# A change to a kernel

A Trainium2 kernel in raw Bass. Each change is traced through the code before it is run; then its result is given, and at the end why.

## The inputs

From the reference program:

~~~python
kernel_name = 'mk_cond_resid_d2_seqx_r2_b19722'
_drawn_inputs = setup_inputs
def setup_inputs(seed: int=0):
    np.random.seed(seed)
    _w = jnp.asarray
    def _rec_inputs():
        import jax
        import jax.numpy as jnp
        _rk = jax.random.key(seed)
        x = -0.000125 + 0.9999 * jax.random.normal(jax.random.fold_in(_rk, 1), (8, 512, 2048), jnp.float32)
        _lenS = 512 - jax.random.randint(jax.random.fold_in(_rk, 7), (8,), 0, max(1, 512 // 4) + 1, jnp.int32)
        _lenS2 = 512 - jax.random.randint(jax.random.fold_in(_rk, 8), (8,), 0, max(1, 512 // 4) + 1, jnp.int32)
        itok_B_3_7 = jax.random.randint(jax.random.fold_in(_rk, 11), (8,), 3, 8, jnp.int32)
        itok_B_0_23 = jax.random.randint(jax.random.fold_in(_rk, 12), (8,), 0, 24, jnp.int32)
        return (x, itok_B_3_7, itok_B_0_23)
    x, itok_B_3_7, itok_B_0_23 = _rec_inputs()
    def _L0_cond_setup():
        import jax, jax.numpy as jnp
        import numpy as np
        MAX_LORAS, OUT, IN = (8, 2048, 2048)
        B, S = (4, 1024)
        key = jax.random.key(seed)
        k1, k2, k3 = jax.random.split(key, 3)
        x = jax.random.normal(k1, (B, S, IN), dtype=jnp.float32)
        weight = jax.random.normal(k2, (MAX_LORAS, OUT, IN), dtype=jnp.float32) * 0.02
        adapter_ids = jax.random.randint(k3, (B,), 0, MAX_LORAS, dtype=jnp.int32)
        return {'x': x, 'weight': weight, 'adapter_ids': adapter_ids}
    _L0_cond_all = _L0_cond_setup()
    _L0_cond_in = {k: v for k, v in _L0_cond_all.items() if k in ('weight',)}
    del _L0_cond_all
    def _L1_cond_setup():
        import jax, jax.numpy as jnp
        import numpy as np
        R = 16
        ALPHA = 32
        SCALING = ALPHA / R
        SLOTS = 32
        IN_F = 2048
        OUT_F = 2048
        B, T = (8, 512)
        key = jax.random.key(seed)
        k1, k2, k3, k4, k5, k6 = jax.random.split(key, 6)
        x = jax.random.normal(k1, (B, T, IN_F), dtype=jnp.float32)
        adapter_mapping = jax.random.randint(k2, (B,), 0, SLOTS, dtype=jnp.int32)
        W = jax.random.normal(k3, (OUT_F, IN_F), dtype=jnp.float32) * 0.02
        b = jax.random.normal(k4, (OUT_F,), dtype=jnp.float32) * 0.02
        lora_As = jax.random.normal(k5, (SLOTS, IN_F, R), dtype=jnp.float32) * 0.02
        lora_Bs = jax.random.normal(k6, (SLOTS, R, OUT_F), dtype=jnp.float32) * 0.02
        return {'x': x, 'adapter_mapping': adapter_mapping, 'W': W, 'b': b, 'lora_As': lora_As, 'lora_Bs': lora_Bs}
    _L1_cond_all = _L1_cond_setup()
    _L1_cond_in = {k: v for k, v in _L1_cond_all.items() if k in ('W', 'b', 'lora_As', 'lora_Bs')}
    del _L1_cond_all
    return {'x': x, 'itok_B_3_7': itok_B_3_7, 'itok_B_0_23': itok_B_0_23, 'L0_cond_weight': _L0_cond_in['weight'], 'L1_cond_W': _L1_cond_in['W'], 'L1_cond_b': _L1_cond_in['b'], 'L1_cond_lora_As': _L1_cond_in['lora_As'], 'L1_cond_lora_Bs': _L1_cond_in['lora_Bs']}
def setup_inputs(seed=0):
    import zlib
    import numpy as np
    out = dict(_drawn_inputs(seed))
    spreads = {}
    factors = {'L1_cond_b': 5.385}
    for name, (base, spread) in spreads.items():
        noise = np.random.default_rng([zlib.crc32(name.encode()), seed]).standard_normal(out[name].shape)
        drawn = base * np.exp(spread * noise) if base else spread * noise
        out[name] = jnp.asarray(drawn.astype(out[name].dtype))
    for name, factor in factors.items():
        out[name] = (out[name] * factor).astype(out[name].dtype)
    return out
~~~

## The kernel

This version passes the check below. Parts that the changes do not touch are left out, as marked.

~~~python
from contextlib import ExitStack
import concourse.bass as bass
from concourse import mybir
P = 128
F32 = mybir.dt.float32
F32R = mybir.dt.float32r
I32 = mybir.dt.int32
ALU = mybir.AluOpType
ACT = mybir.ActivationFunctionType
LORA_SCALING = 32.0 / 16.0
A_SUM = [(2, 0, ALU.subtract), (1, 3, ALU.subtract), (0, 3, ALU.add), (2, 3, ALU.add), (0, None, None),
         (0, 1, ALU.add), (3, None, None)]
# ... lines 13 to 15 left out
INTO = [((3, 1),), ((0, 1),), ((0, 1), (3, 1)), ((2, 1), (3, -1)), ((1, 1), (3, 1)), ((0, -1), (1, 1)),
        ((0, -1), (2, -1))]
FIRST = [1, 4, 3, 0]
LAST = [6, 5, 6, 4]
# ... lines 20 to 22 left out
INNER = 7
IN_X = [True, False, True, False, True, True, False]
BEGIN = [True, True, False, False, False, False, True]
INNER_INTO = [0, 3, 1, 1, 3, 2, 0]
INNER_FIRST = [0, 2, 5, 1]
INNER_LAST = [6, 3, 5, 4]
# ... lines 29 to 36 stand in the diff
    SLOTS, _, _, R = lora_a.shape
    HALF = KT // 2
    PARTS = 2
    KP = KT // PARTS
    NG = P // (2 * R)
    TILES = NB * NT
    Q = NT // 4
    OUTER = len(A_SUM)
    PER_GROUP = OUTER * INNER
# ... lines 46 to 59 stand in the diff
    def x1_stores(n):
# ... lines 61 to 66 stand in the diff
        bias_sb = ctx.enter_context(nc.sbuf_tensor("bias_sb", [P, NT], F32))
        ids_sb = ctx.enter_context(nc.sbuf_tensor("ids_sb", [1, 2, NB], I32))
        banks = [ctx.enter_context(nc.psum_tensor(f"bank{i}", [P, TOK], F32)) for i in range(8)]
# ... lines 70 to 78 stand in the diff
            x_hi = sb1("x_hi", [P, KT, TOK], F32R)
            x_lo = sb1("x_lo", [P, KT, TOK], F32R)
            w_hi.append(sb1("w_hi1", [P, KT, P], F32R))
            w_lo = [sb1(f"w_lo{s}", [P, KT, P], F32R) for s in range(2)]
            x1_raw = [sb1(f"x1_raw{s}", [P, TOK]) for s in range(2)]
            x1_hi = [sb1(f"x1_hi{s}", [P, TOK], F32R) for s in range(2)]
            x1_lo = [sb1(f"x1_lo{s}", [P, TOK], F32R) for s in range(2)]
            x1_neg = [sb1(f"x1_neg{s}", [P, TOK]) for s in range(2)]
            h_mix = sb1("h_mix", [P, TOK], F32R)
            a_raw = sb1("a_raw", [P, KT, R])
# ... lines 89 to 95 stand in the diff
            def sb2(name, shape, dt=F32):
# ... lines 97 to 102 stand in the diff
            xq.append(sb2("xq2", [P, Q, TOK]))
            xq.append(xq3)
            c3 = sb2("c3", [P, 4, Q, TOK])
            c0 = sb2("c0", [P, 4, Q, TOK])
            c2 = sb2("c2", [P, 4, Q, TOK])
            c1 = sb2("c1", [P, 4, Q, TOK])
            c_sum = [c0, c1, c2, c3]
        bank_y, bank_x = banks[0:4], banks[4:8]
        ids_loaded = sem("ids_loaded")
        bias_loaded = sem("bias_loaded")
        w_loaded = [[sem(f"w_loaded{s}_{part}") for part in range(PARTS)] for s in range(2)]
# ... lines 114 to 131 left out
        b_ready = sem("b_ready")
        h_part = sem("h_part")
# ... lines 134 to 150 stand in the diff
        xc_hi_done = sem("xc_hi_done")
        xc_ready = sem("xc_ready")
        acc_done = sem("acc_done")
# ... lines 154 to 173 stand in the diff
            sp.dma_start(ids_sb[:, 0, :], ids0).then_inc(ids_loaded, 16)
            sp.dma_start(ids_sb[:, 1, :], ids1).then_inc(ids_loaded, 16)
            for c in range(2):
                sp.dma_start(x_raw[:, c * KX:(c + 1) * KX], xT[0, c]).then_inc(x_first[c], 16)
            sp.dma_start(bias_sb[:], bias).then_inc(bias_loaded, 16)
            sp.wait_ge(ids_loaded, 32)
            for b in range(NB):
                adapter = sp.value_load(ids_sb[0:1, 0, b:b + 1], min_val=0, max_val=ADAPTERS - 1)
                for t in range(NT):
                    n = b * NT + t
                    s = n % 2
                    if n >= 2:
                        sp.wait_ge(w_ready, (n - 1) * PARTS)
                    for part in range(PARTS):
# ... lines 188 to 201 stand in the diff
                pool.dma_start(x_raw[:, c * KX:(c + 1) * KX], xT[b, c]).then_inc(x_loaded[c], 16)
            def load_a(b):
# ... lines 204 to 206 left out
            def load_b(b, half):
                if 2 * b + half > 0:
                    pool.wait_ge(b_ready, 2 * b + half)
                slot = pool.value_load(ids_sb[0:1, 1, b:b + 1], min_val=0, max_val=SLOTS - 1)
                for copy in range(P // R):
# ... lines 212 to 237 stand in the diff
                if B_SUM[o] is None:
                    source = x1s[group * 4 + B_PLAIN[o] % 2 * 2 + right,
                                 B_PLAIN[o] // 2 * HALF + row:B_PLAIN[o] // 2 * HALF + row + Q]
# ... lines 241 to 268 stand in the diff
            load_a(0)
            load_q(0)
            negatives = 0
            for b in range(NB):
                for t in range(NT):
                    n = b * NT + t
                    s = n % 2
                    quad = t // HALF * 2 + b % 4 // 2
                    pool.wait_ge(x1_sum, n + 1)
                    pool.dma_start(x1s[b, t], x1_raw[s][:]).then_inc(x1_stored[s], 16)
                    for i in BEGINS[quad]:
                        pool.dma_start(xss[b // 4, i, b % 2, t % HALF], x1_raw[s][:]).then_inc(x1_stored[s], 16)
                    for i in ADDS[quad]:
                        pool.dma_start(xss[b // 4, i, b % 2, t % HALF], x1_raw[s][:],
                                       accum_op=ALU.add).then_inc(x1_stored[s], 16)
                    for i in SUBTRACTS[quad]:
                        negatives += 1
                        pool.wait_ge(x1_neg_done, negatives)
                        pool.dma_start(xss[b // 4, i, b % 2, t % HALF], x1_neg[s][:],
# ... lines 288 to 314 stand in the diff
                        load_xq(0, 1)
# ... lines 316 to 381 stand in the diff
                s = n % 2
                act.wait_ge(w_loaded[s][part], (n // 2 + 1) * 16)
                ks = slice(part * KP, (part + 1) * KP)
                act.activation(w_hi[s][:, ks], w_raw[s][:, ks], ACT.Copy).then_inc(w_hi_done, 1)
            def x_hi_part(b, c):
# ... lines 387 to 390 left out
                act.activation(x_hi[:, c * KX:(c + 1) * KX, :], x_raw[:, c * KX:(c + 1) * KX, :],
                               ACT.Copy).then_inc(x_hi_done, 1)
            def a_hi(b):
                act.wait_ge(a_loaded, (b + 1) * 16)
                for g in range(NG):
                    act.activation(a_mix[:, :, g, 0:R], a_raw[:], ACT.Copy).then_inc(a_hi_done, 1)
# ... lines 397 to 408 stand in the diff
                act.wait_ge(x1_sum, n + 1)
                if n >= 2:
                    old_b, old_t = divmod(n - 2, NT)
# ... lines 412 to 414 left out
                        act.wait_ge(h_done, old_b + 1)
                act.activation(x1_hi[s][:], x1_raw[s][:], ACT.Copy).then_inc(x1_hi_done, 1)
# ... lines 417 to 438 stand in the diff
            for c in range(XC):
                if c % (XC // 2) == 0:
# ... lines 441 to 445 left out
            for b in range(NB):
                for t in range(NT):
                    n = b * NT + t
                    if t == NT - 1 and b < NB - 1:
# ... lines 450 to 453 left out
                    if n + 2 < TILES:
# ... lines 455 to 457 left out
                    if t == NT - 1 and b < NB - 1:
                        x_hi_part(b + 1, XC - 1)
# ... lines 460 to 484 stand in the diff
                s = n % 2
                ks = slice(part * KP, (part + 1) * KP)
                dve.wait_ge(w_hi_done, n * PARTS + part + 1)
                dve.tensor_tensor(w_lo[s][:, ks], w_raw[s][:, ks], w_hi[s][:, ks].bitcast(F32),
                                  ALU.subtract).then_inc(w_ready, 1)
            def x_lo_part(b, c):
                ks = slice(c * KX, (c + 1) * KX)
                dve.wait_ge(x_hi_done, b * XC + c + 1)
                dve.tensor_tensor(x_lo[:, ks, :], x_raw[:, ks, :], x_hi[:, ks, :].bitcast(F32),
                                  ALU.subtract).then_inc(x_ready, 1)
            def a_lo(b):
                for g in range(NG):
                    dve.wait_ge(a_hi_done, b * NG + g + 1)
                    dve.tensor_tensor(a_mix[:, :, g, R:2 * R], a_raw[:], a_mix[:, :, g, 0:R].bitcast(F32),
                                      ALU.subtract).then_inc(a_ready, 1)
            def h_lo(b):
                dve.wait_ge(h_hi_done, b + 1)
                for g in range(1, NG, 2):
                    rows = slice(g * 2 * R, (g + 1) * 2 * R)
                    dve.tensor_tensor(h_mix[rows, :], h_sum[rows, :], h_mix[rows, :].bitcast(F32),
                                      ALU.subtract).then_inc(h_ready, 1)
            def b_lo(b, half):
                dve.wait_ge(b_hi_done, 2 * b + half + 1)
# ... lines 508 to 548 stand in the diff
                ks = slice(h * (Q // SPLITS), (h + 1) * (Q // SPLITS))
                dve.wait_ge(xc_hi_done, s * SPLITS + h + 1)
                dve.tensor_tensor(xc[s % 2][:, 1, ks], xq[PLACE[s % INNER]][:, ks], xc[s % 2][:, 0, ks].bitcast(F32),
                                  ALU.subtract).then_inc(xc_ready, 1)
# ... lines 553 to 560 left out
            for b in range(NB):
                for t in range(NT):
                    n = b * NT + t
                    s = n % 2
                    if t == NT - 1 and b < NB - 1:
# ... lines 566 to 570 left out
                    dve.tensor_tensor(x1_raw[s][:], sums[s][:], x_raw[:, t, :], ALU.add).then_inc(x1_sum, 1)
                    if n + 2 < TILES:
# ... lines 573 to 575 left out
                    dve.tensor_tensor(x1_lo[s][:], x1_raw[s][:], x1_hi[s][:].bitcast(F32),
                                      ALU.subtract).then_inc(x1_ready, 1)
                    if t == NT - 1 and b < NB - 1:
                        x_lo_part(b + 1, XC - 1)
# ... lines 580 to 591 stand in the diff
            for h in range(SPLITS):
                xc_lo(1, h)
            for s in range(SEQ):
                outer, j = divmod(s, INNER)
# ... lines 596 to 602 stand in the diff
                        dve.wait_ge(acc_free, (s - 1) * Q + m + 1)
                    for quad, sign in INTO[o]:
                        tile = c_sum[quad][:, i, m]
                        if m == 0 and FIRST[quad] == o and INNER_FIRST[i] == j:
                            dve.wait_ge(c_loaded[quad][i], (group + 1) * 16)
                        if sign > 0:
                            op = dve.tensor_tensor(tile, bank[m][:], tile, ALU.add)
# ... lines 610 to 623 stand in the diff
                b, t, s = n // NT, n % NT, n % 2
                pe.wait_ge(x1_ready, n + 1)
                if t == 0:
                    pe.wait_ge(a_ready, (b + 1) * NG)
                    if b > 0:
                        pe.wait_ge(h_ready, b * (NG // 2))
                a_k = a_mix[:, t, :, :].rearrange("p q r -> p (q r)")
# ... lines 631 to 640 stand in the diff
                    s = n % 2
                    if n >= 2:
                        pe.wait_ge(x1_sum, n - 1)
                    for k in range(KT):
# ... lines 645 to 653 left out
                            mm.then_inc(tile_done, 1)
                        elif t == NT - 1 and k % KX == KX - 1:
# ... lines 656 to 670 stand in the diff
                    if s >= BANK_BEFORE[j]:
# ... lines 672 to 680 stand in the diff
                        pe.matmul(bank[m][:], w[:, 0, k, :], x[:, 0, k, :], start=(k == 0 and BEGIN[j]), stop=False,
                                  skip_group_check=not BEGIN[j])
                        pe.matmul(bank[m][:], w[:, 0, k, :], x[:, 1, k, :], start=False, stop=False,
                                  skip_group_check=not BEGIN[j])
                        mm = pe.matmul(bank[m][:], w[:, 1, k, :], x[:, 0, k, :], start=False,
                                       stop=(k == Q - 1), skip_group_check=not BEGIN[j])
# ... lines 687 to 699 stand in the diff
    from concourse.bass_utils import run_bass_kernel_spmd
# ... lines 701 to 703 left out
    arrays = {
# ... lines 705 to 708 left out
        "w1T": c(L1_cond_W.reshape(nt, P, kt, P).transpose(0, 3, 2, 1)),
# ... lines 710 to 716 left out
    yT = nc.dram_tensor("yT", (nb, nt, P, tok), F32, kind="ExternalOutput").ap()
    build(nc, *args, yT)
    r = run_bass_kernel_spmd(nc, [arrays], core_ids=[0])
    return c(r.results[0]["yT"].reshape(nb, d, tok).transpose(0, 2, 1))
~~~

## The check

Each version is built for the chip and then run in the instruction-level simulator with its race detector on. The run must end, and the outputs must be finite and agree with the reference within bounds. A version can fail by a data race, a semaphore race, a deadlock, NaN or inf, wrong values, a read of memory that it has not written, or a refusal by the build. The simulator fills memory that was never written with NaN and refuses most reads of bytes that still belong to an earlier tile.

## Change 1, to the kernel above

~~~diff
--- before.py
+++ after.py
@@ -29,8 +29,9 @@
 PLACE = [0, 0, 0, 3, 1, 0, 2]
 BANK_BEFORE = [2, 2, 2, 2, 2, 1, 3]
 HAS_SUM = [False, True, True, False, True, True, False]
-SPLIT = [0, 6, 5, 1, 4, 2, 3]
-SPLIT_AT = [(0, 1), (2, 3), (4,), (5, 6)]
+LOW_RANK = {(0, 4): 0, (0, 5): 4, (1, 4): 8, (1, 5): 12, (2, 0): 16, (2, 4): 20, (2, 5): 24, (3, 0): 28,
+            (3, 4): 32, (3, 5): 36, (4, 4): 40, (4, 5): 44, (5, 0): 48, (5, 4): 52, (5, 5): 56, (6, 0): 60}
+LOW_RANK_OF = [(3, 0), (1, 0), (1, 1), (3, 1), (0, 0), (2, 0), (2, 1), (0, 1)]
 def build(nc, xT, ids0, ids1, w0T, w1T, bias, lora_a, lora_b, yT):
     NB, XC, _, KX, TOK = xT.shape
     ADAPTERS, NT, _, KT, _ = w0T.shape
@@ -46,14 +47,16 @@
     SEQ = (NB // 4) * PER_GROUP
     UNITS = OUTER * Q
     WL = 5
-    XR = 4
+    BM = 3
     SPLITS = 2
+    LOW = 4 * Q * 4
     def scratch(name, shape):
         return nc.dram_tensor(name, shape, F32, kind="Internal").ap()
     x1s = scratch("x1s", (NB, NT, P, TOK))
     xss = scratch("xss", (NB // 4, 5, 2, HALF, P, TOK))
-    cis = scratch("cis", (NB, NT, P, TOK))
-    w1s = scratch("w1s", (PER_GROUP, Q, P, 2, Q, P))
+    w1s = scratch("w1s", (PER_GROUP, Q, P, Q, P))
+    hs = scratch("hs", (NB, P, TOK))
+    bs = scratch("bs", (NB, 2, P, HALF * P))
     def x1_writes(n):
         quad = n % NT // HALF * 2 + n // NT % 4 // 2
         return 1 + len(BEGINS[quad] + ADDS[quad] + SUBTRACTS[quad])
@@ -61,6 +64,15 @@
         return sum(x1_writes(i) for i in range(n % 2, n + 1, 2))
     def xc_sums(until):
         return sum(HAS_SUM[s % INNER] for s in range(until))
+    def low_rank_tile(s):
+        outer, j = divmod(s, INNER)
+        first = LOW_RANK.get((outer % OUTER, j))
+        return None if first is None else outer // OUTER * LOW + first
+    def low_rank_place(i):
+        group, e = divmod(i, LOW)
+        quad, right = LOW_RANK_OF[e // HALF]
+        row, m = divmod(e % HALF, Q)
+        return group * 4 + quad % 2 * 2 + right, quad // 2 * HALF + e % HALF, quad, row * 2 + right, m
     with ExitStack() as ctx:
         def sem(name):
             return ctx.enter_context(nc.semaphore(name))
@@ -70,9 +82,8 @@
         with ExitStack() as first:
             def sb1(name, shape, dt=F32):
                 return first.enter_context(nc.sbuf_tensor(name, shape, dt))
-            q_raw = [sb1(f"q_raw{i}", [P, 2, HALF, P]) for i in range(2)]
-            q_out = [sb1(f"q_out{i}", [P, 2, Q, P], F32R) for i in range(2)]
-            sb1("q_rest", [P, 1024])
+            q_raw = [sb1(f"q_raw{i}", [P, 2, HALF, P]) for i in range(3)]
+            sb1("q_rest", [P, 1920])
             x_raw = sb1("x_raw", [P, KT, TOK])
             w_raw = [sb1(f"w_raw{s}", [P, KT, P]) for s in range(2)]
             w_hi = [sb1("w_hi0", [P, KT, P], F32R)]
@@ -89,7 +100,6 @@
             a_mix = sb1("a_mix", [P, KT, NG, 2 * R], F32R)
             b_raw = sb1("b_raw", [P, HALF * P])
             b_mix = sb1("b_mix", [P, HALF * P], F32R)
-            xr = [sb1(f"xr{i}", [P, TOK]) for i in range(XR)]
         sums = banks[0:2]
         h_sum = banks[2]
         with ExitStack() as second:
@@ -97,6 +107,8 @@
                 return second.enter_context(nc.sbuf_tensor(name, shape, dt))
             wl = [sb2(f"wl{i}", [P, 2, Q, P], F32R) for i in range(WL)]
             xq = [sb2("xq0", [P, Q, TOK])]
+            hm = sb2("hm", [P, TOK], F32R)
+            bm = [sb2(f"bm{i}", [P, P], F32R) for i in range(BM)]
             xc = [sb2(f"xc{i}", [P, 2, Q, TOK], F32R) for i in range(2)]
             xq.append(sb2("xq1", [P, Q, TOK]))
             xq3 = sb2("xq3", [P, Q, TOK])
@@ -134,17 +146,19 @@
         h_done = sem("h_done")
         h_hi_done = sem("h_hi_done")
         h_ready = sem("h_ready")
-        xr_loaded = [sem(f"xr_loaded{i}") for i in range(XR)]
-        lora_done = sem("lora_done")
-        ci_done = sem("ci_done")
-        ci_stored = [sem(f"ci_stored{i}") for i in range(XR)]
-        q_loaded = [sem(f"q_loaded{i}") for i in range(2)]
+        h_stored = sem("h_stored")
+        b_stored = sem("b_stored")
+        q_loaded = [sem(f"q_loaded{i}") for i in range(3)]
         q_added = sem("q_added")
-        q_hi_done = sem("q_hi_done")
-        q_ready = sem("q_ready")
-        q_stored = [sem(f"q_stored{i}") for i in range(2)]
+        q_stored = sem("q_stored")
         xq_loaded = [sem(f"xq_loaded{i}") for i in range(4)]
         wl_loaded = [sem(f"wl_loaded{i}") for i in range(WL)]
+        wl_hi_done = sem("wl_hi_done")
+        wl_ready = sem("wl_ready")
+        hm_loaded = sem("hm_loaded")
+        bm_loaded = [sem(f"bm_loaded{i}") for i in range(BM)]
+        low_rank_done = sem("low_rank_done")
+        low_rank_added = sem("low_rank_added")
         c_loaded = [[sem(f"c_loaded{q}_{i}") for i in range(4)] for q in range(4)]
         y_stored = [[sem(f"y_stored{q}_{i}") for i in range(4)] for q in range(4)]
         term_done = sem("term_done")
@@ -154,20 +168,15 @@
         acc_free = sem("acc_free")
         def unit_quads(u):
             return [quad for quad in A_SUM[u // Q][:2] if quad is not None]
-        def q_sum_count(u):
-            return sum(len(unit_quads(i)) - 1 + 4 for i in range(u))
-        def q_load_count(u, i):
-            return sum(len(unit_quads(v)) > i for v in range(u + 1))
-        def piece(which):
-            return q_raw[0][:, which // 2, which % 2 * Q:(which % 2 + 1) * Q]
-        q_of = [0, 3, 0, 1, 2, 3, 1]
-        LORA_FROM, LORA_UNTIL = 4, 4 + NT // 2
-        def lora_tiles(b, t):
-            if b == 0 or not LORA_FROM <= t < LORA_UNTIL:
-                return []
-            return [(t - LORA_FROM) * 2 + i for i in range(2)]
-        def late_lora(s):
-            return s // INNER < 2 and s % INNER in (4, 5), s // INNER * HALF + (s % INNER - 4) * Q
+        def q_sum_count(u, step):
+            return sum(len(unit_quads(i)) - 1 + 4 for i in range(u)) + (step > 0) * (len(unit_quads(u)) - 1) + (
+                0, 0, 2, 3, 4)[step]
+        def q_load_count(u, buf):
+            return sum((v + i) % 3 == buf for v in range(u + 1) for i in range(len(unit_quads(v))))
+        def piece(u, which):
+            return q_raw[u % 3][:, which // 2, which % 2 * Q:(which % 2 + 1) * Q]
+        q_store = [[(0, 0), (6, 1), (5, 3)], [(1, 3), (4, 2)], [(2, 0)], [(3, 1)]]
+        Q_STORES = [3, 5, 6, 7]
         block = ctx.enter_context(nc.Block())
         @block.sync
         def _(sp):
@@ -188,14 +197,33 @@
                         ks = slice(part * KP, (part + 1) * KP)
                         sp.dma_start(w_raw[s][:, ks], w0T[bass.ds(adapter, 1), t, :, ks]
                                      .rearrange("a p k o -> (a p) k o")).then_inc(w_loaded[s][part], 16)
-            for i in range(2):
-                sp.wait_ge(q_stored[i], UNITS * INNER // 2 * 16)
+            def load_bm(i):
+                b, o = low_rank_place(i)[0:2]
+                sp.dma_start(bm[i % BM][:].bitcast(F32), bs[b, o // HALF, :, o % HALF * P:(o % HALF + 1) * P]
+                             ).then_inc(bm_loaded[i % BM], 16)
+            def load_hm(i):
+                sp.dma_start(hm[:].bitcast(F32), hs[low_rank_place(i)[0]]).then_inc(hm_loaded, 16)
+            sp.wait_ge(q_stored, UNITS * INNER * 16)
             for s in range(SEQ):
                 for m in range(Q):
                     n = s * Q + m
                     if n >= WL:
                         sp.wait_ge(acc_done, n - WL + 1)
-                    sp.dma_start(wl[n % WL][:].bitcast(F32), w1s[s % PER_GROUP, m]).then_inc(wl_loaded[n % WL], 16)
+                    sp.dma_start(wl[n % WL][:, 1].bitcast(F32), w1s[s % PER_GROUP, m]).then_inc(wl_loaded[n % WL], 16)
+                    if n == WL:
+                        sp.wait_ge(b_stored, NB * 2 * 16)
+                        for i in range(BM):
+                            load_bm(i)
+                        load_hm(0)
+                    old = low_rank_tile((n - WL) // Q) if n >= WL else None
+                    if old is not None:
+                        i = old + (n - WL) % Q
+                        sp.wait_ge(low_rank_done, i + 1)
+                        if i + BM < 2 * LOW:
+                            load_bm(i + BM)
+                        if (i + 1) % NT == 0 and i + 1 < 2 * LOW:
+                            sp.wait_ge(h_stored, NB * 16)
+                            load_hm(i + 1)
         @block.gpsimd
         def _(pool):
             def load_x(b, c):
@@ -212,26 +240,25 @@
                     pool.dma_start(b_raw[copy * R:(copy + 1) * R, :],
                                    lora_b[bass.ds(slot, 1), :, half * HALF * P:(half + 1) * HALF * P]
                                    .rearrange("s r n -> (s r) n")).then_inc(b_loaded, 16)
+            def store_b(b, half):
+                pool.wait_ge(b_ready, 2 * b + half + 1)
+                pool.dma_start(bs[b, half], b_mix[:].bitcast(F32)).then_inc(b_stored, 16)
+            def store_h(b):
+                pool.wait_ge(h_ready, (b + 1) * (NG // 2))
+                pool.dma_start(hs[b], h_mix[:].bitcast(F32)).then_inc(h_stored, 16)
             def load_q(u):
                 for i, quad in enumerate(unit_quads(u)):
+                    buf = (u + i) % 3
                     for row in range(2):
                         tile = quad // 2 * HALF + row * Q + u % Q
                         ks = slice(quad % 2 * HALF, quad % 2 * HALF + HALF)
-                        pool.dma_start(q_raw[i][:, row], w1T[tile, :, ks]).then_inc(q_loaded[i], 16)
-            def store_q(c):
-                u, i = divmod(c, INNER)
-                pool.wait_ge(q_ready, c + 1)
-                pool.dma_start(w1s[u // Q * INNER + SPLIT[i], u % Q], q_out[c % 2][:].bitcast(F32)
-                               ).then_inc(q_stored[c % 2], 16)
-            def load_xr(b, o):
-                i = b * NT + o
-                if i >= XR:
-                    pool.wait_ge(ci_stored[i % XR], i // XR * 16)
-                pool.dma_start(xr[i % XR][:], x1s[b, o]).then_inc(xr_loaded[i % XR], 16)
-            def store_ci(b, o):
-                i = b * NT + o
-                pool.wait_ge(ci_done, i + 1)
-                pool.dma_start(cis[b, o], xr[i % XR][:]).then_inc(ci_stored[i % XR], 16)
+                        pool.dma_start(q_raw[buf][:, row], w1T[tile, :, ks]).then_inc(q_loaded[buf], 16)
+            def store_q(u, step):
+                if step == 0:
+                    pool.wait_ge(q_loaded[u % 3], q_load_count(u, u % 3) * 2 * 16)
+                pool.wait_ge(q_added, q_sum_count(u, step + 1))
+                for j, which in q_store[step]:
+                    pool.dma_start(w1s[u // Q * INNER + j, u % Q], piece(u, which)).then_inc(q_stored, 16)
             def load_xq(outer, q):
                 group, o = divmod(outer, OUTER)
                 row, right = q // 2 * Q, q % 2
@@ -241,28 +268,34 @@
                 else:
                     source = xss[group, B_SUM[o], right, row:row + Q]
                 pool.dma_start(xq[q][:], source.rearrange("t p n -> p t n")).then_inc(xq_loaded[q], 16)
-            def add_terms(s):
-                if s >= SEQ or not HAS_SUM[s % INNER]:
-                    return
-                j, loads = s % INNER, (s // INNER + 1) * 16
-                into = xq[PLACE[j]][:]
-                if j == 1:
-                    pool.wait_ge(xq_loaded[1], loads)
-                    pool.wait_ge(xc_ready, s * SPLITS)
-                    pool.tensor_tensor(into, xq[1][:], into, ALU.subtract).then_inc(term_done, 1)
-                if j in (2, 4):
-                    pool.wait_ge(xq_loaded[3], loads)
-                    pool.wait_ge(xc_ready, s * SPLITS)
-                    pool.tensor_tensor(into, xq[3][:], into, ALU.subtract).then_inc(term_done, 1)
-                if j == 5:
-                    pool.wait_ge(xq_loaded[2], loads)
-                    pool.tensor_tensor(into, xq[2][:], into, ALU.subtract).then_inc(term_done, 1)
             def place_of(group, quad, i):
                 return group * 4 + quad % 2 * 2 + i % 2, quad // 2 * HALF + i // 2 * Q
             def load_c(group, quad, i):
                 b, t = place_of(group, quad, i)
-                pool.dma_start(c_sum[quad][:, i], cis[b, t:t + Q].rearrange("t p n -> p t n")
+                pool.dma_start(c_sum[quad][:, i], x1s[b, t:t + Q].rearrange("t p n -> p t n")
                                ).then_inc(c_loaded[quad][i], 16)
+            def wl_lo(n):
+                pool.wait_ge(wl_hi_done, n + 1)
+                w = wl[n % WL]
+                pool.tensor_tensor(w[:, 1], w[:, 1].bitcast(F32), w[:, 0].bitcast(F32), ALU.subtract
+                                   ).then_inc(wl_ready, 1)
+            def add_terms(s, h):
+                if s >= SEQ or not HAS_SUM[s % INNER]:
+                    return
+                j, loads = s % INNER, (s // INNER + 1) * 16
+                ks = slice(h * (Q // SPLITS), (h + 1) * (Q // SPLITS))
+                into = xq[PLACE[j]][:, ks]
+                if j == 1:
+                    pool.wait_ge(xq_loaded[1], loads)
+                    pool.wait_ge(xc_ready, (s - 1) * SPLITS + h + 1)
+                    pool.tensor_tensor(into, xq[1][:, ks], into, ALU.subtract).then_inc(term_done, 1)
+                if j in (2, 4):
+                    pool.wait_ge(xq_loaded[3], loads)
+                    pool.wait_ge(xc_ready, (s - 1) * SPLITS + h + 1)
+                    pool.tensor_tensor(into, xq[3][:, ks], into, ALU.subtract).then_inc(term_done, 1)
+                if j == 5:
+                    pool.wait_ge(xq_loaded[2], loads)
+                    pool.tensor_tensor(into, xq[2][:, ks], into, ALU.subtract).then_inc(term_done, 1)
             for c in range(2, XC):
                 pool.dma_start(x_raw[:, c * KX:(c + 1) * KX], xT[0, c]).then_inc(x_first[c], 16)
             pool.wait_ge(ids_loaded, 32)
@@ -288,27 +321,23 @@
                                        accum_op=ALU.add).then_inc(x1_stored[s], 16)
                     if b < NB - 1 and t % KX == KX - 1:
                         load_x(b + 1, t // KX)
-                    if b > 0 and t in (0, 4):
-                        load_b(b - 1, t // 4)
+                    if t in (0, 6):
+                        load_b(b, t // 6)
+                    if t in (4, 10):
+                        store_b(b, t // 10)
                     if t == 3 and b < NB - 1:
                         pool.wait_ge(a_ready, (b + 1) * NG)
                         load_a(b + 1)
-                    if b > 0 and t == LORA_FROM - 1:
-                        for o in range(2):
-                            load_xr(b - 1, o)
-                    for o in lora_tiles(b, t):
-                        if o + 2 < NT:
-                            load_xr(b - 1, o + 2)
-                    for o in lora_tiles(b, t):
-                        store_ci(b - 1, o)
+                    if t == 1 and b > 0:
+                        store_h(b - 1)
                     if n < UNITS * 4:
-                        for i in SPLIT_AT[n % 4]:
-                            store_q(n // 4 * INNER + i)
-                        if n % 4 == 3 and n // 4 + 1 < UNITS:
-                            load_q(n // 4 + 1)
+                        u, step = divmod(n, 4)
+                        store_q(u, step)
+                        if step == 1 and u + 1 < UNITS:
+                            pool.wait_ge(q_stored, u * INNER * 16)
+                            load_q(u + 1)
                     if n == TILES - 11:
-                        for i in range(2):
-                            pool.wait_ge(q_stored[i], UNITS * INNER // 2 * 16)
+                        pool.wait_ge(q_stored, UNITS * INNER * 16)
                         load_xq(0, 0)
                     if n == TILES - 2:
                         pool.wait_ge(w_ready, TILES * PARTS)
@@ -316,66 +345,64 @@
                         load_xq(0, 3)
                         pool.wait_ge(tile_done, TILES - 1)
                         load_xq(0, 2)
+                        for i in range(3):
+                            wl_lo(i)
             pool.wait_ge(tile_done, TILES)
             for i in (0, 3, 1, 2):
                 load_c(0, 3, i)
-            add_terms(1)
-            for i in (0, 3, 1, 2):
-                load_c(0, 0, i)
-            load_b(NB - 1, 0)
-            for o in range(XR):
-                load_xr(NB - 1, o)
-            for s in range(SEQ):
+            for h in range(SPLITS):
+                add_terms(1, h)
+            for n in range(3, SEQ * Q + 13):
+                if n < SEQ * Q:
+                    wl_lo(n)
+                s, step = divmod(n - 4, Q)
                 outer, j = divmod(s, INNER)
-                group, o = divmod(outer, OUTER)
-                if outer + 1 < SEQ // INNER and j in (3, 4, 5):
-                    pool.wait_ge(xc_ready, (s + 2) * SPLITS)
-                    for q in ((1, 3), (0,), (2,))[j - 3]:
-                        load_xq(outer + 1, q)
-                add_terms(s + 2)
-                if s == 4:
-                    load_b(NB - 1, 1)
-                late, first_tile = late_lora(s)
-                if late:
-                    for m in range(Q):
-                        store_ci(NB - 1, first_tile + m)
-                    for m in range(Q):
-                        if first_tile + m + XR < NT:
-                            load_xr(NB - 1, first_tile + m + XR)
-                if s == 2 * INNER:
-                    for i in range(XR):
-                        pool.wait_ge(ci_stored[i], TILES // XR * 16)
+                if step == 1:
+                    add_terms(s + 2, 0)
+                if step == 3 and s >= 0:
+                    add_terms(s + 2, 1)
+                    if outer < SEQ // INNER - 1 and j in (3, 4, 5):
+                        pool.wait_ge(xc_ready, (s + 2) * SPLITS)
+                        for q in ((1, 3), (0,), (2,))[j - 3]:
+                            load_xq(outer + 1, q)
+                if n == 5:
+                    for i in (0, 3, 1, 2):
+                        load_c(0, 0, i)
+                if n == 8:
+                    store_h(NB - 1)
+                    pool.wait_ge(h_stored, NB * 16)
+                    pool.wait_ge(b_stored, NB * 2 * 16)
                     for i in range(2):
                         pool.wait_ge(x1_stored[i], x1_stores(TILES - 2 + i) * 16)
-                    for quad in (2, 1):
-                        for i in (0, 3, 1, 2):
-                            load_c(0, quad, i)
-                for quad, _ in INTO[o]:
-                    i = INNER_INTO[j]
-                    if LAST[quad] == o and INNER_LAST[i] == j:
-                        b, t = place_of(group, quad, i)
-                        if group == 0:
-                            pool.wait_ge(acc_free, (s + 1) * Q)
-                            pool.dma_start(yT[b, t:t + Q].rearrange("t p n -> p t n"), c_sum[quad][:, i]
-                                           ).then_inc(y_stored[quad][i], 16)
-                if group == 1:
-                    for m in range(Q):
+                if n in (9, 13):
+                    for i in (0, 2, 1, 3):
+                        load_c(0, (1, 2)[n // 13], i)
+                if step == 1 and s >= 1:
+                    for done, load in ((s - 1, False), (s - 3, True)):
+                        if not 0 <= done < SEQ:
+                            continue
+                        done_outer, done_j = divmod(done, INNER)
+                        group, o = divmod(done_outer, OUTER)
+                        i = INNER_INTO[done_j]
                         for quad, _ in INTO[o]:
-                            i = INNER_INTO[j]
-                            if LAST[quad] == o and INNER_LAST[i] == j:
+                            if LAST[quad] == o and INNER_LAST[i] == done_j:
                                 b, t = place_of(group, quad, i)
-                                pool.wait_ge(acc_free, s * Q + m + 1)
-                                pool.dma_start(yT[b, t + m], c_sum[quad][:, i, m]).then_inc(y_stored[quad][i], 16)
-                if 2 <= s < PER_GROUP + 2:
-                    old_o, old_j = divmod(s - 2, INNER)
-                    for quad, _ in INTO[old_o]:
-                        i = INNER_INTO[old_j]
-                        if LAST[quad] == old_o and INNER_LAST[i] == old_j:
-                            pool.wait_ge(y_stored[quad][i], 16)
-                            load_c(1, quad, i)
+                                if load and group == 0:
+                                    pool.wait_ge(y_stored[quad][i], 16)
+                                    load_c(1, quad, i)
+                                if not load and done < SEQ - 1:
+                                    pool.wait_ge(acc_free, (done + 1) * Q)
+                                    pool.dma_start(yT[b, t:t + Q].rearrange("t p n -> p t n"), c_sum[quad][:, i]
+                                                   ).then_inc(y_stored[quad][i], 16)
+                                if not load and done == SEQ - 1:
+                                    for m in range(Q):
+                                        pool.wait_ge(acc_free, done * Q + m + 1)
+                                        pool.dma_start(yT[b, t + m], c_sum[quad][:, i, m]
+                                                       ).then_inc(y_stored[quad][i], 16)
             for quad in range(4):
                 for i in range(4):
-                    pool.wait_ge(y_stored[quad][i], (1 + Q) * 16)
+                    last = LAST[quad] == OUTER - 1 and INNER_LAST[i] == INNER - 1
+                    pool.wait_ge(y_stored[quad][i], (1 + (Q if last else 1)) * 16)
         @block.scalar
         def _(act):
             def w_hi_part(n, part):
@@ -397,12 +424,12 @@
             def h_hi(b):
                 act.wait_ge(h_done, b + 1)
                 if b > 0:
-                    act.wait_ge(lora_done, b * NT)
+                    act.wait_ge(h_stored, b * 16)
                 act.activation(h_mix[:], h_sum[:], ACT.Copy).then_inc(h_hi_done, 1)
             def b_hi(b, half):
                 act.wait_ge(b_loaded, (2 * b + half + 1) * 16 * (P // R))
                 if b + half > 0:
-                    act.wait_ge(lora_done, b * NT + half * HALF)
+                    act.wait_ge(b_stored, (2 * b + half) * 16)
                 act.activation(b_mix[:], b_raw[:], ACT.Copy, scale=LORA_SCALING).then_inc(b_hi_done, 1)
             def x1_hi_part(n):
                 s = n % 2
@@ -417,22 +444,18 @@
                 if n % NT >= HALF:
                     act.wait_ge(x1_stored[s], x1_stores(n - 2) * 16)
                     act.activation(x1_neg[s][:], x1_raw[s][:], ACT.Copy, scale=-1.0).then_inc(x1_neg_done, 1)
-            def q_hi(c):
-                u, i = divmod(c, INNER)
-                act.wait_ge(q_loaded[0], q_load_count(u, 0) * 2 * 16)
-                added = q_sum_count(u) + len(unit_quads(u)) - 1 + (0, 0, 0, 1, 2, 3, 4)[i]
-                if added > 0:
-                    act.wait_ge(q_added, added)
-                if c >= 2:
-                    act.wait_ge(q_stored[c % 2], c // 2 * 16)
-                act.activation(q_out[c % 2][:, 0], piece(q_of[SPLIT[i]]), ACT.Copy).then_inc(q_hi_done, 1)
+            def wl_hi(n):
+                act.wait_ge(wl_loaded[n % WL], (n // WL + 1) * 16)
+                if n >= WL:
+                    act.wait_ge(acc_done, n - WL + 1)
+                act.activation(wl[n % WL][:, 0], wl[n % WL][:, 1].bitcast(F32), ACT.Copy).then_inc(wl_hi_done, 1)
             def xc_hi(s, h):
                 ks = slice(h * (Q // SPLITS), (h + 1) * (Q // SPLITS))
                 place = PLACE[s % INNER]
                 if s >= 2:
                     act.wait_ge(acc_done, (s - 1) * Q)
                 if HAS_SUM[s % INNER]:
-                    act.wait_ge(term_done, xc_sums(s + 1))
+                    act.wait_ge(term_done, xc_sums(s) * SPLITS + h + 1)
                 else:
                     act.wait_ge(xq_loaded[place], (s // INNER + 1) * 16)
                 act.activation(xc[s % 2][:, 0, ks], xq[place][:, ks], ACT.Copy).then_inc(xc_hi_done, 1)
@@ -460,25 +483,24 @@
                     if t == 0 and b > 0:
                         h_hi(b - 1)
                         a_hi(b)
-                    if b > 0 and t in (2, 7):
-                        b_hi(b - 1, t // 7)
-                    if n < UNITS * 4:
-                        for i in SPLIT_AT[n % 4]:
-                            q_hi(n // 4 * INNER + i)
+                    if t in (2, 8):
+                        b_hi(b, t // 8)
                     if n == TILES - 4:
                         act.wait_ge(x1_sum, TILES - HALF)
                         for h in range(SPLITS):
                             xc_hi(0, h)
+                    if n == TILES - 2:
+                        for i in range(3):
+                            wl_hi(i)
             act.wait_ge(x1_sum, TILES)
-            for s in range(1, SEQ):
-                for h in range(SPLITS):
-                    xc_hi(s, h)
-                if s == 1:
+            xc_hi(1, 0)
+            for n in range(3, SEQ * Q):
+                s, m = divmod(n, Q)
+                wl_hi(n)
+                if m >= 2 and s + 1 < SEQ:
+                    xc_hi(s + 1, m - 2)
+                if n == 4:
                     h_hi(NB - 1)
-                if s == 2:
-                    b_hi(NB - 1, 0)
-                if s == INNER + 2:
-                    b_hi(NB - 1, 1)
         @block.vector
         def _(dve):
             def w_lo_part(n, part):
@@ -508,41 +530,34 @@
                 dve.scalar_tensor_tensor(out=b_mix[P // 2:P, :], in0=b_raw[P // 2:P, :], scalar=LORA_SCALING,
                                          in1=b_mix[P // 2:P, :].bitcast(F32), op0=ALU.mult,
                                          op1=ALU.subtract).then_inc(b_ready, 1)
-            def add_lora(b, o, bank):
-                i = b * NT + o
-                dve.wait_ge(lora_done, i + 1)
-                dve.wait_ge(xr_loaded[i % XR], (i // XR + 1) * 16)
-                dve.scalar_tensor_tensor(out=xr[i % XR][:], in0=bank[:], scalar=bias_sb[:, o:o + 1],
-                                         in1=xr[i % XR][:], op0=ALU.add, op1=ALU.add).then_inc(ci_done, 1)
-            def q_lo(c):
-                i = c % INNER
-                dve.wait_ge(q_hi_done, c + 1)
-                dve.tensor_tensor(q_out[c % 2][:, 1], piece(q_of[SPLIT[i]]), q_out[c % 2][:, 0].bitcast(F32),
-                                  ALU.subtract).then_inc(q_ready, 1)
-            def split_q(n):
-                u, step = divmod(n, 4)
-                c = u * INNER
+            def add_low_rank(i, bank):
+                b, o, quad, inner, m = low_rank_place(i)
+                dve.wait_ge(low_rank_done, i + 1)
+                dve.wait_ge(c_loaded[quad][inner], (i // LOW + 1) * 16)
+                tile = c_sum[quad][:, inner, m]
+                dve.scalar_tensor_tensor(out=tile, in0=bank[:], scalar=bias_sb[:, o:o + 1], in1=tile, op0=ALU.add,
+                                         op1=ALU.add).then_inc(low_rank_added, 1)
+            def sum_q(u, step):
+                a = [piece(u, which) for which in range(4)]
                 if step == 0:
-                    dve.wait_ge(q_loaded[0], q_load_count(u, 0) * 2 * 16)
+                    dve.wait_ge(q_loaded[u % 3], q_load_count(u, u % 3) * 2 * 16)
                     if len(unit_quads(u)) > 1:
-                        dve.wait_ge(q_loaded[1], q_load_count(u, 1) * 2 * 16)
-                        dve.tensor_tensor(q_raw[0][:], q_raw[0][:], q_raw[1][:], A_SUM[u // Q][2]).then_inc(q_added, 1)
-                    q_lo(c)
-                    q_lo(c + 1)
+                        other = (u + 1) % 3
+                        dve.wait_ge(q_loaded[other], q_load_count(u, other) * 2 * 16)
+                        dve.tensor_tensor(q_raw[u % 3][:], q_raw[u % 3][:], q_raw[other][:], A_SUM[u // Q][2]
+                                          ).then_inc(q_added, 1)
                 if step == 1:
-                    q_lo(c + 2)
-                    dve.wait_ge(q_ready, c + 3)
-                    dve.tensor_tensor(piece(3), piece(3), piece(2), ALU.add).then_inc(q_added, 1)
-                    q_lo(c + 3)
+                    dve.wait_ge(q_added, q_sum_count(u, 1))
+                    dve.wait_ge(q_stored, (u * INNER + Q_STORES[0]) * 16)
+                    dve.tensor_tensor(a[3], a[3], a[2], ALU.add).then_inc(q_added, 1)
+                    dve.wait_ge(q_added, q_sum_count(u, 1) + 1)
+                    dve.tensor_tensor(a[2], a[0], a[2], ALU.subtract).then_inc(q_added, 1)
                 if step == 2:
-                    dve.tensor_tensor(piece(2), piece(0), piece(2), ALU.subtract).then_inc(q_added, 1)
-                    q_lo(c + 4)
-                    dve.tensor_tensor(piece(0), piece(3), piece(0), ALU.subtract).then_inc(q_added, 1)
+                    dve.wait_ge(q_added, q_sum_count(u, 2))
+                    dve.tensor_tensor(a[0], a[3], a[0], ALU.subtract).then_inc(q_added, 1)
                 if step == 3:
-                    q_lo(c + 5)
-                    dve.wait_ge(q_added, q_sum_count(u) + len(unit_quads(u)) - 1 + 3)
-                    dve.tensor_tensor(piece(1), piece(1), piece(0), ALU.subtract).then_inc(q_added, 1)
-                    q_lo(c + 6)
+                    dve.wait_ge(q_added, q_sum_count(u, 3))
+                    dve.tensor_tensor(a[1], a[1], a[0], ALU.subtract).then_inc(q_added, 1)
             def xc_lo(s, h):
                 if s >= SEQ:
                     return
@@ -580,12 +595,10 @@
                     if t == 0 and b > 0:
                         h_lo(b - 1)
                         a_lo(b)
-                    if b > 0 and t in (2, 7):
-                        b_lo(b - 1, t // 7)
-                    for i, o in enumerate(lora_tiles(b, t)):
-                        add_lora(b - 1, o, banks[3 + i])
+                    if t in (2, 8):
+                        b_lo(b, t // 8)
                     if n < UNITS * 4:
-                        split_q(n)
+                        sum_q(n // 4, n % 4)
                     if n == TILES - 4:
                         for h in range(SPLITS):
                             xc_lo(0, h)
@@ -596,7 +609,7 @@
                 group, o = divmod(outer, OUTER)
                 i = INNER_INTO[j]
                 bank = bank_x if IN_X[j] else bank_y
-                late, first_tile = late_lora(s)
+                first_low = low_rank_tile(s)
                 for m in range(Q):
                     dve.wait_ge(acc_done, s * Q + m + 1)
                     if s > 0:
@@ -610,14 +623,13 @@
                         else:
                             op = dve.tensor_tensor(tile, tile, bank[m][:], ALU.subtract)
                     op.then_inc(acc_free, 1)
-                    if late:
-                        add_lora(NB - 1, first_tile + m, bank_y[m])
+                    if first_low is not None:
+                        dve.wait_ge(acc_free, s * Q + m + 1)
+                        add_low_rank(first_low + m, bank_y[m])
                     if s == 0 and m == 1:
                         h_lo(NB - 1)
                     if s > 0 and m in (1, 2):
                         xc_lo(s + 1, m - 1)
-                    if m == Q - 1 and s in (1, INNER + 1):
-                        b_lo(NB - 1, s // INNER)
         @block.tensor
         def _(pe):
             def add_h(n):
@@ -631,10 +643,6 @@
                 pe.matmul(h_sum[:], a_k, x1_hi[s][:], start=(t == 0), stop=False)
                 mm = pe.matmul(h_sum[:], a_k, x1_lo[s][:], start=False, stop=(t == NT - 1))
                 mm.then_inc(h_done if t == NT - 1 else h_part, 1)
-            def low_rank(b, o, bank):
-                pe.wait_ge(b_ready, 2 * b + o // HALF + 1)
-                pe.matmul(bank[:], b_mix[:, o % HALF * P:(o % HALF + 1) * P], h_mix[:], start=True,
-                          stop=True).then_inc(lora_done, 1)
             for b in range(NB):
                 for t in range(NT):
                     n = b * NT + t
@@ -656,15 +664,10 @@
                             mm.then_inc(x_free, 1)
                     if n > 0:
                         add_h(n - 1)
-                    for i, o in enumerate(lora_tiles(b, t)):
-                        if (b - 1) * NT + o >= 2:
-                            pe.wait_ge(ci_done, (b - 1) * NT + o - 1)
-                        low_rank(b - 1, o, banks[3 + i])
-            pe.wait_ge(ci_done, (NB - 1) * NT)
             for s in range(SEQ):
                 outer, j = divmod(s, INNER)
                 bank = bank_x if IN_X[j] else bank_y
-                late, first_tile = late_lora(s)
+                first_low, before = low_rank_tile(s), low_rank_tile(s - 1)
                 for m in range(Q):
                     n = s * Q + m
                     w, x = wl[n % WL], xc[s % 2]
@@ -672,9 +675,9 @@
                         pe.wait_ge(acc_free, (s - BANK_BEFORE[j]) * Q + m + 1)
                     if s == 1 and m == 0:
                         pe.wait_ge(h_ready, NB * (NG // 2))
-                    if j == 6 and outer < 2:
-                        pe.wait_ge(ci_done, (NB - 1) * NT + outer * HALF + Q + m + 1)
-                    pe.wait_ge(wl_loaded[n % WL], (n // WL + 1) * 16)
+                    if j in (1, 6) and before is not None:
+                        pe.wait_ge(low_rank_added, before + m + 1)
+                    pe.wait_ge(wl_ready, n + 1)
                     for k in range(Q):
                         if m == 0 and k % (Q // SPLITS) == 0:
                             pe.wait_ge(xc_ready, s * SPLITS + k // (Q // SPLITS) + 1)
@@ -687,13 +690,16 @@
                     mm.then_inc(acc_done, 1)
                     if n == 0:
                         add_h(TILES - 1)
-                    if late:
-                        if j == 4:
-                            pe.wait_ge(h_ready, NB * (NG // 2))
+                    if first_low is not None:
+                        i = first_low + m
+                        if j == 5:
+                            pe.wait_ge(low_rank_added, before + m + 1)
+                        elif s > 0:
                             pe.wait_ge(acc_free, (s - 1) * Q + m + 1)
-                        else:
-                            pe.wait_ge(ci_done, (NB - 1) * NT + first_tile - Q + m + 1)
-                        low_rank(NB - 1, first_tile + m, bank_y[m])
+                        pe.wait_ge(hm_loaded, (i // NT + 1) * 16)
+                        pe.wait_ge(bm_loaded[i % BM], (i // BM + 1) * 16)
+                        pe.matmul(bank_y[m][:], bm[i % BM][:], hm[:], start=True, stop=True
+                                  ).then_inc(low_rank_done, 1)
 def kernel(x, itok_B_3_7, itok_B_0_23, L0_cond_weight, L1_cond_W, L1_cond_b, L1_cond_lora_As, L1_cond_lora_Bs):
     import numpy as np
     import concourse.bacc as bacc
~~~

### Trace

1. Hunks in order.
 - Tables: `SPLIT`/`SPLIT_AT` go; `LOW_RANK` and `LOW_RANK_OF` arrive.
 - DRAM: `cis` goes, `w1s` halves, `hs` and `bs` arrive.
 - SBUF: three `q_raw`, no `q_out` or `xr`; new `hm` and `bm[3]`.
 - Semaphores: `q_stored` becomes single; `wl_hi_done`, `wl_ready`, `hm_loaded`, `bm_loaded`, `low_rank_done`, `low_rank_added` are new.
 - SP loads `wl[:,1]`, `bm`, `hm`. Pool stores pieces, `h_mix`, `b_mix`, runs `wl_lo` and half-size `add_terms`.
 - ACT runs `wl_hi`. DVE runs `sum_q` and `add_low_rank`. PE runs the low-rank matmul inside phase two.

2. Constants. x is (8,512,2048), so NB=8, NT=KT=16, TOK=512, HALF=8, Q=4, TILES=128, R=16, NG=4. PER_GROUP=49, SEQ=98, UNITS=28, LOW=4·4·4=64. `LOW_RANK` has 16 keys, starts 0 to 60 by 4, so 64 tiles per group and 128 in all, which equals NB·NT. SP's bound `2 * LOW`=128 agrees.

3. Phase-one space, bytes per partition. Old: q_raw 2·2·8·128·4=16384, q_out 2·2·4·128·4=8192, q_rest 4096, total 28672. New: q_raw 3·8192=24576, q_rest 1920·4=7680, total 32256, growth 3584. The `xr` removal gives back 4·2048=8192. Net shrink in phase one. Phase two grows by hm 2048 and bm 3·512=1536, total 3584, exactly the growth before x_raw, so xc0 starts shift alike: wl 5·4096=20480, xq0 8192, hm+bm 3584, sum 32256. xc0 thus starts where x_raw starts, and before, 28672 matched likewise. The second scope total: 32256+xc 32768+xq1, xq3, xq2 24576+c 4·32768=131072, sum 220672 bytes plus bias 64 and ids 64. Limit?

4. 220672 + bias_sb 16·4=64 + ids 2·8·4=64 =220800. The active partition is 224 KiB=229376; the Trainium skill's SBUF page gives about 208 KiB=212992 after the descriptor carveout. The old total was 217216+128=217344, also above 212992, and it passed, so the carveout is not taken in full here. Whether 220800 fits under 229376: yes, 8576 spare. An exact reserve of the builder is not printed; the xq3 position and how the scopes overlap sit in the omitted lines.

5. Overlay of phase two onto phase one. wl0..2 (0..12288) are loaded by SP after `q_stored` reaches UNITS·INNER·16, so q_raw is dead for stores. wl3, wl4 end at 20480, xq0 20480..28672, all of it inside q_raw up to 24576 and q_rest. DVE's last reads precede: each store waits `q_added`, and store step 3 waits count through step 3. The last reader of q_raw[other] is step 0. Closed. hm/bm at 28672..32256 lie in q_rest, untouched.

6. `sum_q` on unit u. A0=a[0] etc. Q_STORES[0]=3: step 0 stores pieces 0,1,3. Step 1 alters a[3], a[2] after q_stored ≥ (7u+3)·16. Can later stores fill that count? Step 1's stores wait `q_added` of step 1, which follows this wait; so only the first three count. The previous units are all counted by 7u. Step 2 writes a[0], whose store (0,0) is among the first three. Step 3 writes a[1], whose store (6,1) is too. a[3]'s step-1 store (1,3) only meets reads. a[2]'s store (4,2) likewise; a[0] (2,0) is read in step 3. Exact multiples hold.

7. `q_sum_count(u, step)` with step up to 4: tuple (0,0,2,3,4), matching added op counts 0,2,1,1 plus the pair sum. For step 0, count(u,1)=base+pair. Right. Step 1's second op waits count(u,1)+1; it reads a[0], a[2] while (4,2)'s store waits for it. Step 1's first op reads old a[2], and the second's write follows a wait. Good.

8. q buffer rotation: u uses u%3 and (u+1)%3; u+1 uses (u+1)%3 and (u+2)%3. `load_q(u+1)` runs at step 1 of unit u after `q_stored` ≥ 7u·16. Buffer (u+1)%3 is "other" for u, read by step 0's sum; pool has passed `q_added` count(u,2). Buffer (u+2)%3=(u-1)%3 held unit u-1, all stored. But is the q_stored wait a semaphore race, since u's stores are also in flight?

9. Stores of unit u (5 already issued) could fill the count for u-1's last. Wait value 7u·16, with up to 7u+5 issued. However, DVE's step 1 waited q_stored (7u+3)·16, and pool saw `q_added` count(u,2), which follows that wait. At the time of that DVE wait exactly 7u+3 stores had been issued, so all had landed. Closed for ordering. As a detector matter, the pool's wait is satisfied already by an ordered chain.

10. Values in `w1s`: j list (0,0),(6,1),(5,3),(1,3),(4,2),(2,0),(3,1). The old mapping q_of=[0,3,0,1,2,3,1] by SPLIT=[0,6,5,1,4,2,3]: j0:0, j6:1, j5:3, j1:3 new, j4:2, j2:0, j3:1. Identical, with old sums in the same order (piece 2 = 0−2 after piece 3 += 2).

11. b schedule. `load_b(b,0)` at t=0 waits `b_ready` 2b; `load_b(b,1)` at t=6 waits 2b+1. ACT `b_hi` t=2, 8; DVE `b_lo` same. Pool stores at t=4, 10. `b_hi` waits `b_stored` (2b+half)·16, one store in flight at a time. Pool issues t=6's load after b_ready, so b_raw is free. `store_b` at t=4 waits b_ready produced at DVE t=2: no cycle. ids are waited on pool. `b_lo` per call increments b_ready once; its full-width b_mix is initialised by ACT.

12. h: `store_h(b-1)` at t=1 waits `h_ready` b·2. ACT `h_hi(b)` waits `h_stored` b·16, issued at t=1 of block b+... with one in flight. For b=7: pool stores at n==8, `h_hi(7)` on ACT at n==4, `h_lo` DVE at s=0,m=1. But h_mix lies where in phase two?

13. h_mix, a_mix and b_mix lie late in phase one; phase two's c tensors overlay them. Phase-one offsets: x_raw at 32256 +32768=65024; w_raw 2·8192=81408; w_hi0 89600; a left-out line may add or place xq3; x_hi, x_lo 32768 each; w_hi1 8192, w_lo 16384; x1_raw, hi, lo, neg 16384; h_mix 2048. If nothing sits between: x_hi 89600..122368, x_lo ..155136, w_hi1 ..163328, w_lo ..179712, x1 ..196096 (raw 179712, hi 183808, lo 187904, neg 192000), h_mix ..198144, a_raw 1024 ..199168, a_mix 16·4·32·4=8192 ..207360, b_raw 4096 ..211456, b_mix ..215552.
 Phase two: xc 32256..65024, xq1 ..73216, xq3 ..81408, xq2 ..89600, c3 ..122368, c0 ..155136, c2 ..187904, c1 ..220672. So c3 equals x_hi and c0 equals x_lo; c2 covers w_hi1, w_lo, x1_raw, x1_hi; c1 covers x1_lo, neg, h_mix, a, b.

14. Loads of c3 wait `tile_done` 128: x_hi and x_lo dead. `load_c(0,0)` likewise. c1 (n==9) and c2 (n==13) follow `h_stored` 128, `b_stored` 256, `x1_stored`. h_stored 128 implies h_lo and the last add_h, so x1_hi, x1_lo, a_mix are read. b_raw was read before b_stored. x1_neg's stores are in x1_stored. Index (1,2)[n//13]: n=9 gives 1, n=13 gives 2. But n runs to SEQ·Q+12=404, so 13 occurs. Fine.

15. wl chain. SP for n≥5 waits `acc_done` n-4, then loads wl[:,1]; PE's reads finished. ACT `wl_hi` waits load and acc_done, pool `wl_lo` waits wl_hi_done, writes wl[:,1] in place. PE waits `wl_ready` n+1, which transitively includes hi. Pool's op has two SBUF inputs, legal, and F32R out. PE reads rounded hi and lo.

16. xq2, xq3 timing: `wl_lo(0..2)` at TILES-2 after load_xq(0,2), which waits tile_done 127; ACT `wl_hi(0..2)` at the same n; SP loads after q_stored. No cycle: q stores end at n=111.

17. Pool phase two deadlock check. n=3: wl_lo(3) needs wl_hi(3), on ACT after xc_hi(1,0), which needs term_done 1 from add_terms(1,0), done already. ACT n=3: s=0, m=3 → xc_hi(1,1). add_terms(1) waits xq_loaded and xc_ready h+1 from xc_lo(0). ACT n=5 needs acc_done 1. ACT n=6 calls xc_hi(2,0): acc_done 4, term_done xc_sums(2)·2+1=3. Pool's add_terms(2,0) is at step 1 of s=0, n=5: waits xq_loaded[3], xc_ready 3 = xc_lo(1,0), done by DVE before its loop. Reached. n=8: store_h(7) waits h_ready 16, from h_lo(7) at DVE s=0,m=1, which needs h_hi at ACT n==4 and `h_done` 8.

18. PE: add_h(127) after n=0. DVE s=0, m=0 includes add_low_rank(?) — (0,0) is not a key, `first_low` None for s=0..3. The first low tiles are at s=4. So SP's `load_hm(0)` at n==WL waits only `b_stored` and omits h_stored; batch place: LOW_RANK_OF[0]=(3,0): b=0·4+3%2·2+0=2. hs[2] was stored at b=3,t=1 by pool; what orders it with SP's load? ACT `h_hi(3)` waited h_stored 48 before continuing, and acc_done chains from ACT. Closed.

19. `hm` reloading: e//HALF changes every 8 tiles, while SP reloads when (i+1)%NT==0, and PE waits i//NT. Pairs: (3,0),(1,0): b=2,2; (1,1),(3,1): 3,3; (0,0),(2,0): 0,0; (2,1),(0,1): 1,1. Sixteen tiles per hm. Group 1 gives b+4. Matches.

20. Quad readiness: LOW_RANK_OF quad 3, inner row·2+right; place_of(i) uses i%2 right, i//2 row: agrees. `c_loaded` (group+1)·16. Tile order versus final accumulation: LAST=[6,5,6,4] means quad 1 finishes at o=5, quad 3 at o=4. Quad 3 tiles: i in 0..7 (keys (0,4),(0,5)) and 24..31 at o=2. Quad 1: 8..23 at o=1,2. Quad 0: 32..39, 56..63, the last at o=5 (5,5) and (6,0) 60: row 1, right 1, inner 3, INNER_LAST[3]=4 at o=6, later than j=0. Quad 2: 40..55. All before their stores at o=6. In group 1, c loads: quad 3 is reloaded in o=4 of group 0. Early enough; quad 1 after o=5; quad 0 and 2 after o=6, needed later at group 1 o=3.

21. Are group-1 loads late against pool order? Quad 0's FIRST is o=1 in group 1; DVE waits c_loaded, pool issues load at s done+3. Last group-0 store done=48 loads at s=51, o=0. Fine. Inside group 0: quad 1 first use is FIRST=4, but low rank (1,4) s=11 needs c1 loaded at n=9. Fine.

22. Bank hazards: at s=4, IN_X true, so bank_y is idle for main. j=3 is y with BEGIN false; chain y: j=1 begin, j=3 adds. Low rank at j=4 uses start=True on bank_y after acc_free (s-1)·Q+m+1. j=5 is x, low rank waits `low_rank_added` before+m+1. j=6 is y with BEGIN true, before = tile of j=5: waits. At j=0 (x): low rank after s-1 (j=6) freed; next j=1 waits before. j=5 without j=4? Keys always pair. Good.

23. `add_low_rank` operands: bank (PSUM) plus SBUF tile, scalar pointer: one PSUM tensor, legal. DVE waits `acc_free` s·Q+m+1 before it, ordering the same-tile case. A later main update of the same tile lacks a wait on `low_rank_added`?

24. Next writer of the same tile: at s=4, i 0..3 is quad 3, inner 0, m 0..3. INNER_INTO[4]=3; s=5 hits inner 2; s=6 hits inner 0, INTO[0]=quad 3, tile (3,0,m). DVE order separates by several instructions, and main updates wait acc_done, which at j=6 follows PE's `low_rank_added` wait for j=5 (i 4+m, later than i 0..3). At s=6 INNER_INTO[6]=0 touches tile i=0..3, added earlier, so covered. Tiles i=4..7 (quad 3, inner 2) are next touched at s=12. For (2,0): i=16..19 is quad 1, right 1, inner 1, s=14, INTO[2] is quads 0,3; unrelated. Closed. The y store of (quad, inner) waits only acc_free: final adds occur much later on the DVE, so low adds are covered.

25. bm reuse: SP waits `low_rank_done` i+1 then loads i+3; PE's count (i//3+1)·16; at most one load per buffer in flight. Reads of bs use o%HALF from o//HALF halves, matching load_b. SP order: low_rank_done for s=(n-5)//4 is waited after wl load n, and PE needs wl only up to n-5's low rank. PE's low rank of n-5 depends on DVE add of earlier tiles. No cycle. Final five n: SP's loop ends at 391, covering old up to n=386, s=96; the last low rank is s=49+42=91. All loaded.

26. End of pool loop: n to 404. Step 1 with s=(404-4)//4=100 at n=405? n=404: step 0; n=401: step 1, s=99, done=98 skipped and 96. Store for done=97 needs s=98, step 1, n=397: reached. acc_free waits fit. Final y wait: the last tile is INNER_LAST[0]=6 with LAST 6, quads 0 and 2, i=0: only done==97 gets Q stores. Matches (1+4).

27. Pool blocking: at n=s·4+5 pool waits acc_free (done+1)·Q with done=s-1. DVE s-1 needs acc_done 4s, wl_ready up to 4s; pool has done wl_lo to 4s+5, which itself needs acc_done 4s+1. No cycle. add_terms(s+2,1) at n=4s+7 waits xc_ready (s+1)·2+2: xc_lo(s+1,1) runs on DVE at s, m=2; needs acc_done 4s+3, wl_ready 4s+3. ACT xc_hi(s+2,0) comes at n=4(s+1)+2, after wl_hi(4s+6); pool reaches step 1 of s at n=4s+5. Good. load_xq for outer+1 waits xc_ready (s+2)·2, whose xc_lo(s+1) is already needed.

28. xq overwrite: j=3 reloads xq1, xq3. xq3 is read by j=4's add_terms at s+2 of j=2, and xq1 by j=1 and by PLACE[4]=1 for j=4, read in xc_hi/lo(4). The wait xc_ready (s+2)·2 at j=3 covers s+1 = j=4. j=4 reloads xq0 after j=5 (PLACE 0). j=5 reloads xq2 after j=6 (PLACE 2). Pool-to-pool term reads complete before their xc. Closed.

29. Weighing: the riskiest access is the in-place c tile and the single bank_y low-rank use; `pe.wait_ge(low_rank_added, before + m + 1)` closes it. The residual doubts are the single `q_stored` semaphore with several stores in flight (step 9) and omitted lines. No printed line fails; the forecast is that it should pass.

Verdict before the run: it passes the check (chance of passing: 72 in 100).

### Result

The version passed the check. It also gave the right result on a Trainium2 chip.

## Why change 1 passed

A near version failed with a data race:

~~~text
RaceCondition: Single-core race (core 0)
READ(c3) without proper synchronization with prior op WRITE(c3) which is DVE instruction #809, but this READ is only synchronized with DVE instructions through #806.
Prior Instruction I-10636 : DVE TensorTensor wait:S[c_loaded3_2]>=16 out=[dt.float32@c3_set+4096:[[8192, 128], [1, 512]]] in=[dt.float32@bank4_set:[[512, 128], [1, 512]], dt.float32@c3_set+4096:[[8192, 128], [1, 512]]] op=AluOpType.add  update:S[acc_free]++1
[cut]
~~~

From that version to this one:

~~~diff
--- before.py
+++ after.py
@@ -625,4 +625,5 @@
                     op.then_inc(acc_free, 1)
                     if first_low is not None:
+                        dve.wait_ge(acc_free, s * Q + m + 1)
                         add_low_rank(first_low + m, bank_y[m])
                     if s == 0 and m == 1:
~~~

The easiest break is at `(0, 5): 4`. At s = 5, j = 5 and o = 0, `INTO[0]` sends the main sum to `c_sum[3][:, 2, m]`. `low_rank_place(4 + m)` gives quad 3 and inner 2, the same tile, and `add_low_rank` reads it right after the main add. Recounting all sixteen keys, no other has its main add and its low-rank add on one tile.

`dve.wait_ge(acc_free, s * Q + m + 1)` keeps it right. The main add carries `op.then_inc(acc_free, 1)`, so the wait holds until that write is complete; for m = 0 the value is 21.

The near version lacks that line. Its message names the write: `c3_set+4096` is inner 2, m = 0 (2048 elements per inner), fed by `bank4` with `c_loaded3_2`. The reader is not printed; the one added line stands just before `add_low_rank`, whose `scalar_tensor_tensor` is the next code to read that tile. Its `low_rank_done` wait does not follow that write, since nothing that PE waits on before that low-rank matmul comes after it: the latest is `xc_ready` from `xc_lo(5, 1)`, which the DVE runs at s = 4, m = 2. The message says that the read was synchronised with the DVE only through #806, not #809.

The deciding rule is in the message and the Trainium skill's VectorE page: program order on one engine does not make a read after a write safe; a semaphore does. The near version on a chip: not run.

The trace in hindsight. The forecast was right. Step 23 decided it by naming the `acc_free` wait as "ordering the same-tile case", but it never worked out which tile; step 29 credits only `low_rank_added`, which does not order this pair.

False steps:
- Step 4, "217216+128=217344": the old total is 220160+128=220288, that of the first scope with `xr`; the second scope took 217088+128=217216.
- Step 20, "24..31 at o=2": 28..31 belong to key `(3, 0)`, so o = 3. "needed later at group 1 o=3" is wrong for quad 0: `FIRST[0]` is 1, as step 21 says. "quad 3 is reloaded in o=4 of group 0" holds only for inner 1: the pool reloads the other three at s = 35 to 37, in o = 5.
- Step 24, "next touched at s=12": `INTO[1]` holds only quad 0, so quad 3, inner 2 is next touched at s = 19. That step notes that s = 5 hits inner 2, but does not join it with the low-rank adds of i = 4..7 at the same s.

The result settles that the build fits the space. Step 4 is wrong that the place of `xq3` and the overlap of the scopes sit in omitted lines, and step 13 need not have doubted its offsets: every SBUF allocation is printed, in the kernel or in the diff. Only the builder's limit is not.

To carry over. When a change adds a second in-place update to an accumulator tile on VectorE, work out from the index tables whether an earlier instruction writes the same tile, and check that a wait that covers that write, or an explicit drain, stands between them.
